# A change to a kernel

A Trainium2 kernel in raw Bass. Each change is traced through the code before it is run; then its result is given, and at the end why.

## The inputs

From the reference program:

~~~python
kernel_name = 'mk_decoder_postln_d1_seqx_r4_4b40fe'
~~~

The reference program's inputs, by name, type and shape:

~~~text
x: float32 [4, 1024, 256]
ctx_1024: float32 [4, 64, 256]
L0_attn_Wq: float32 [256, 256]
L0_attn_bq: float32 [256]
L0_attn_Wk: float32 [256, 256]
L0_attn_bk: float32 [256]
L0_attn_Wv: float32 [256, 256]
L0_attn_bv: float32 [256]
L0_attn_Wo: float32 [256, 256]
L0_attn_bo: float32 [256]
L0_xattn_Wq: float32 [256, 256]
L0_xattn_bq: float32 [256]
L0_xattn_Wkv: float32 [512, 256]
L0_xattn_bkv: float32 [512]
L0_xattn_Wo: float32 [256, 256]
L0_xattn_bo: float32 [256]
L0_ffn_ln1_w: float32 [256]
L0_ffn_ln1_b: float32 [256]
L0_ffn_w_qkv: float32 [256, 768]
L0_ffn_w_proj: float32 [256, 256]
L0_ffn_ln2_w: float32 [256]
L0_ffn_ln2_b: float32 [256]
L0_ffn_gate_w: float32 [256, 8]
L0_ffn_gate_b: float32 [8]
L0_ffn_w1: float32 [8, 256, 1024]
L0_ffn_w2: float32 [8, 1024, 256]
~~~

## The kernel

This version passes the check below. Parts that the changes do not touch are left out, as marked.

~~~python
from contextlib import ExitStack
import numpy as np
import concourse.bass as bass
from concourse import mybir
F32 = mybir.dt.float32
BF16 = mybir.dt.bfloat16
I32 = mybir.dt.int32
U32 = mybir.dt.uint32
ALU = mybir.AluOpType
ACT = mybir.ActivationFunctionType
AX = mybir.AxisListType
ds = bass.ds
B, S, D, H = 4, 1024, 256, 16
DK = D // H
P = 128
TPB = S // P
NT = B * TPB
KT = D // P
EPS = 1e-5
TOP = 8
G = B * KT
# ... lines 22 to 30 left out
def autocorrelation(nc, ctx, t, dram):
# ... lines 32 to 53 left out
    vwo = sb("vwo", [P, G, D])
# ... lines 55 to 58 left out
    corr = sb("corr", [P, G, S])
    w_sort = sb("w_sort", [P, G, S])
    uv = sb("uv", [P, 2, 256])
    m8 = sb("m8", [P, G, TOP])
    d8 = sb("d8", [P, G, TOP])
    e8 = sb("e8", [P, G, TOP])
    wsum = sb("wsum", [P, G])
    wrec = sb("wrec", [P, G])
    neg_m = sb("neg_m", [P, G])
# ... lines 68 to 72 left out
    zeroed, folded, spectrum, spectrum_T = sem("a_zeroed"), sem("a_folded"), sem("a_spectrum"), sem("a_spectrum_T")
    qk_done, qk_copied, cross_done = sem("a_qk_done"), sem("a_qk_copied"), sem("a_cross_done")
    inv_done, corr_done = sem("a_inv_done"), sem("a_corr_done")
    bo_added = sem("a_bo_added")
    v_done, v_copied, vblk_done, vwo_done, vwo_copied = (sem("a_" + n) for n in (
        "v_done", "v_copied", "vblk_done", "vwo_done", "vwo_copied"))
    tail_local, tail_counted, flag_set = sem("a_tail_local"), sem("a_tail_counted"), sem("a_flag_set")
    diffs, exps, weights, y_done = sem("a_diffs"), sem("a_exps"), sem("a_weights"), sem("a_y_done")
# ... lines 81 to 84 left out
    with nc.Block() as block:
# ... lines 86 to 108 left out
        def _(pool):
            pool.memset(ones[:, :], 1.0).then_inc(zeroed, 1)
            pool.memset(w_sort[:, :, :], 0.0).then_inc(zeroed, 1)
            pool.wait_ge(x_in, 16 * (B + 1))
            with pool.Fori(0, B) as b:
                pool.wait_ge(folded, b + 1)
                pool.tensor_tensor(X[:, ds(b * TPB, TPB), :], X[:, ds(b * TPB, TPB), :],
# ... lines 116 to 121 stand in the diff
                    mm = pe.matmul(ps[c][:, 0:B * DK], w_v[:, k, c * P:(c + 1) * P], xT16[:, k, :],
# ... lines 123 to 125 left out
            for b in range(B):
                for c in range(KT):
                    pe.matmul(ps[4 + b][:, c * D:(c + 1) * D], vblk[:, c, b, :], w_o[:, c, :],
# ... lines 129 to 135 stand in the diff
                                       start=(k == 0), stop=(k == 3))
                    mm.then_inc(spectrum, 1)
# ... lines 138 to 142 left out
                    mm.then_inc(spectrum, 1)
                pe.wait_ge(spectrum_T, 6 * (b + 1))
                pe.wait_ge(vwo_copied, B)
                for f in range(8):
# ... lines 147 to 153 left out
                    mm.then_inc(qk_done, 1)
                pe.wait_ge(cross_done, b + 2)
                for c in range(KT):
# ... lines 157 to 163 left out
                    mm.then_inc(inv_done, 1)
# ... lines 165 to 169 left out
            with pe.If(general > 0):
                pe.wait_ge(gen_weights, G)
# ... lines 172 to 183 left out
            for b in range(B):
# ... lines 185 to 187 left out
                mm.then_inc(y_done, 1)
        @block.scalar
        def _(act):
            act.wait_ge(consts_in, 16 * n_consts)
            for c in range(KT):
                act.wait_ge(v_done, c + 1)
                act.activation(vT[:, c, :], ps[c][:, 0:B * DK], ACT.Identity, bias=b_v[:, c:c + 1]).then_inc(v_copied, 1)
            for b in range(B):
                act.wait_ge(vwo_done, 2 * (b + 1))
                act.activation(vwo[:, b * KT:(b + 1) * KT, :], ps[4 + b][:, :].rearrange("p (k n) -> p k n", k=KT),
# ... lines 198 to 216 stand in the diff
            act.wait_ge(flag_set, 1)
            general = act.value_load(tail_flag[0:1, 0:1], min_val=0, max_val=P)
            with act.If(general > 0):
                for g in range(G):
                    act.wait_ge(sorted_done, g + 1)
                    act.activation(w_sort[:, g, :], w_sort[:, g, :], ACT.Exp, bias=neg_m[:, g:g + 1],
                                   accum_out=wsum[:, g:g + 1]).then_inc(gen_exps, 1)
# ... lines 224 to 229 stand in the diff
                dve.wait_ge(v_copied, c + 1)
# ... lines 231 to 235 left out
            LINKS = 9
# ... lines 237 to 249 stand in the diff
                ch.link(dve.tensor_tensor(cross[:, 4:8, :], cross[:, 4:8, :], prod[:, :, :], ALU.subtract))
# ... lines 251 to 253 left out
                dve.tensor_copy(cross[0:1, 7, :], prod[0:1, 3, :])
# ... lines 255 to 261 stand in the diff
                    dve.tensor_tensor(uv[:, 0, :], ps[2 + c][:, 0:256], prod[:, c, :], ALU.add)
                    ch.link(dve.tensor_tensor(uv[:, 1, :], prod[:, c, :], ps[2 + c][:, 0:256], ALU.subtract))
                    odd = ps[c][:, :].rearrange("p (r n) -> p r n", r=2)
                    row = corr[:, ds(b * KT + c, 1), :].rearrange("p o (a r n) -> p (o a) r n", a=2, r=2)
# ... lines 266 to 275 stand in the diff
            ch.link(dve.tensor_tensor(d8[:, :, :], m8[:, :, :], m8[:, :, 0:1].broadcast_to([P, G, TOP]), ALU.subtract))
            dve.sem_inc(diffs, 1)
# ... lines 278 to 285 left out
            ch.link(dve.tensor_tensor(w_sort[:, :, 0:TOP], e8[:, :, :],
                                      wrec[:, :].unsqueeze(2).broadcast_to([P, G, TOP]), ALU.mult))
# ... lines 288 to 290 left out
            with dve.If(general > 0):
# ... lines 292 to 294 left out
                for g in range(G):
                    with dve.Fori(0, STEPS) as i:
                        st = Chain(dve, sort_steps, 1 + g * STEPS * 2 + i * 2)
                        st.link(dve.max(cur8[:, :], corr[:, g, :]))
                        dve.tensor_copy(w_sort[:, g, ds(i * TOP, TOP)], cur8[:, :])
                        st.link(dve.match_replace(corr[:, g, :], cur8[:, :], corr[:, g, :], LOWEST))
                    dve.sem_inc(sorted_done, 1)
                for g in range(G):
                    dve.wait_ge(gen_exps, g + 1)
                    gs2 = Chain(dve, sort_steps, 1 + G * STEPS * 2 + g)
# ... lines 305 to 315 left out
            dve.sem_inc(weights, 1)
            for b in range(B):
                dve.wait_ge(y_done, b + 1)
                dve.tensor_tensor(X[:, b * TPB, :], X[:, b * TPB, :], ps[4 + b][:, 0:D], ALU.add)
def alone(eng, spare):
    eng.sem_inc(spare, 1)
# ... lines 322 to 331 left out
def cross_attention(nc, ctx, t, dram):
# ... lines 333 to 373 left out
    scores, shifted, probs, probsT, probsT_copied, pv, y_done, yT_done, yT_copied, out_done, res_done = (
        sem(n) for n in ("scores", "shifted", "probs", "probsT", "probsT_copied", "pv", "y_done", "yT_done",
                         "yT_copied", "out_done", "res_done"))
# ... lines 377 to 388 left out
    with nc.Block() as block:
        @block.sync
        def _(sp):
            for dst, src in loads:
                sp.dma_start(dst, src).then_inc(w_in, 16)
        @block.gpsimd
        def _(pool):
            pool.memset(ones_row[:, :], 1.0).then_inc(zeroed, 1)
            pool.memset(vblk[:, :, :, :, :], 0.0).then_inc(zeroed, 1)
            pool.wait_ge(zeroed, 2)
            pool.memset(vblk[0:C, :, :, 0, DK:DK + 1], 1.0).then_inc(zeroed, 1)
            pool.memset(vblk[C:2 * C, :, :, 1, DK:DK + 1], 1.0).then_inc(zeroed, 1)
            pool.wait_ge(zeroed, 4)
            with pool.Fori(0, B) as b:
                pool.wait_ge(var_done, b + 1)
                pool.tensor_tensor(rstd[:, :], mv[:, :, 1], neg_half[:, :], ALU.pow).then_inc(rstd_done, 1)
        @block.tensor
        def _(pe):
# ... lines 407 to 421 left out
            with pe.Fori(0, B) as b:
                n0 = b * TPB
                pe.wait_ge(xs_done, b + 1)
                pe.wait_ge(res_done, n0)
# ... lines 426 to 439 left out
                for s in range(TPB + 2):
                    if s < TPB:
                        if s >= 2:
                            pe.wait_ge(shifted, n0 + s - 1)
                        for c in range(KT):
                            mm = pe.matmul(ps[2 * (s % 2) + c][:, :], qT[:, c, s * P:(s + 1) * P],
                                           kblk[:, c, ds(b, 1), :].rearrange("p o n -> p (o n)"), start=True, stop=True)
                        mm.then_inc(scores, 1)
                    u = s - 1
                    if 0 <= u < TPB:
                        pe.wait_ge(probs, n0 + u + 1)
                        if u >= 1:
                            pe.wait_ge(probsT_copied, n0 + u)
                        for j in range(HP):
                            tr = pe.transpose(ps[4 + j // 4][:, j % 4 * P:(j % 4 + 1) * P],
                                              pr[:, u % 2, 2 * j:2 * j + 2, :].rearrange("p h c -> p (h c)"), ident[:, :])
# ... lines 456 to 469 stand in the diff
                                           start=True, stop=True)
                        mm.then_inc(pv, 1)
                    if 0 <= v < TPB:
                        pe.wait_ge(yT_copied, n0 + v + 1)
# ... lines 474 to 479 left out
        def _(act):
# ... lines 481 to 491 left out
            with act.Fori(0, B) as b:
                n0 = b * TPB
# ... lines 494 to 501 left out
                for s in range(TPB + 2):
                    u, v = s - 1, s - 2
                    if 0 <= u < TPB:
                        act.wait_ge(probsT, n0 + u + 1)
                        if u >= 2:
                            act.wait_ge(pv, n0 + u - 1)
                        act.activation(prT[:, u % 2, :, :], pz[:, 4:6, :].rearrange("p q (j n) -> p (q j) n", j=4),
                                       ACT.Identity).then_inc(probsT_copied, 1)
                    if 0 <= v < TPB:
                        act.wait_ge(yT_done, n0 + v + 1)
                        if v >= 2:
                            act.wait_ge(out_done, n0 + v - 1)
                        act.activation(yT[:, v % 2, :, :], ps[7][:, 0:D].rearrange("p (k n) -> p k n", k=KT),
                                       ACT.Identity).then_inc(yT_copied, 1)
                    if s < TPB:
                        act.wait_ge(shifted, n0 + s + 1)
                        act.activation(pr[:, s % 2, :, :], pr[:, s % 2, :, :], ACT.Exp,
# ... lines 519 to 524 stand in the diff
                dve.tensor_tensor(
                    kblk[:, c, :, :].rearrange("p b (h n) -> p b h n", h=8),
# ... lines 527 to 529 left out
            with dve.Fori(0, B) as b:
                n0 = b * TPB
                ch = Chain(dve, dve_steps, b * LINKS)
                tiles = X[:, ds(n0, TPB), :]
                layer_stats(dve, ch, tiles, stats, mv, spare)
                dve.sem_inc(var_done, 1)
# ... lines 536 to 540 left out
                for s in range(TPB + 2):
                    u, v = s - 1, s - 2
                    if s < TPB:
                        dve.wait_ge(scores, n0 + s + 1)
                        sc = pz[:, 2 * (s % 2):2 * (s % 2) + 2, :].rearrange("p q (h n) -> p (q h) n", h=8)
                        ch.link(dve.tensor_reduce(mx[:, s % 2, :], sc, AX.X, ALU.max))
                        if s >= 2:
                            dve.wait_ge(probsT, n0 + s - 1)
                        dve.tensor_tensor(pr[:, s % 2, :, :], sc,
                                          mx[:, s % 2, :].unsqueeze(2).broadcast_to([P, H, C]), ALU.subtract).then_inc(shifted, 1)
                    if 0 <= u < TPB:
                        dve.wait_ge(pv, n0 + u + 1)
                        o = ps[6][:, 0:H * (DK + 1)].rearrange("p (h d) -> p h d", h=H)
                        ch.link(dve.reciprocal(rec[:, u % 2, :], o[:, :, DK]))
                        if u >= 2:
                            dve.wait_ge(yT_done, n0 + u - 1)
                        dve.tensor_tensor(y[:, u % 2, :].rearrange("p (h d) -> p h d", h=H), o[:, :, 0:DK],
                                          rec[:, u % 2, :].unsqueeze(2).broadcast_to([P, H, DK]), ALU.mult).then_inc(y_done, 1)
# ... lines 559 to 565 stand in the diff
        return ctx.enter_context(nc.sbuf_tensor("sb_c_" + name, shape, dt))
    def sem(name):
# ... lines 568 to 583 left out
    qk_done, high_done, rest_done, mid_done, low_done = (sem(n) for n in (
        "qk_done", "high_done", "rest_done", "mid_done", "low_done"))
    stored = [sem("stored0"), sem("stored1")]
    v_done, v_copied = sem("v_done"), sem("v_copied")
    U = 2 * KT
    loads = [(w[:, :, :], dram["w_qkv"].rearrange("(k p) n -> p k n", p=P)),
             (ln_w[:, :], dram["ln1_w"]), (ln_b[:, :], dram["ln1_b"])]
# ... lines 591 to 596 stand in the diff
                for u in range(U):
                    dst = (dram["q_parts"], dram["k_parts"])[u // KT]
                    sp.wait_ge(high_done, U * b + u + 1)
                    sp.wait_ge(mid_done, U * b + u + 1)
                    sp.wait_ge(low_done, U * b + u + 1)
                    for i in range(3):
                        sp.dma_start(dst[i, ds(b * D + (u % KT) * P, P), :], parts[:, u % 2, i, :]).then_inc(stored[u % 2], 16)
            for q in stored:
                sp.wait_ge(q, 3 * 16 * B * U // 2)
        @block.gpsimd
        def _(pool):
            with pool.Fori(0, B) as b:
                for r in range(2):
# ... lines 610 to 617 stand in the diff
                    pool.tensor_tensor(parts[:, u % 2, 2, :], rest[:, u % 2, :], parts[:, u % 2, 1, :],
                                       ALU.subtract).then_inc(low_done, 1)
        @block.tensor
        def _(pe):
# ... lines 622 to 628 stand in the diff
                                          xs[:, n, k * P:(k + 1) * P], ident[:, :])
                    if n % 4 == 3:
                        tr.then_inc(xT_done, 1)
# ... lines 632 to 640 stand in the diff
                                           xT[:, k, h * 512:(h + 1) * 512], start=(k == 0), stop=(k == KT - 1))
                    mm.then_inc(qk_done, 1)
                for n in range(TPB // 2):
                    for r in range(2):
                        i = 2 * n + r
                        for k in range(KT):
                            mm = pe.matmul(ps[n][:, r * D:(r + 1) * D], xT[:, k, i * P:(i + 1) * P],
                                           w[:, k, 2 * D:3 * D], start=(k == 0), stop=(k == KT - 1))
# ... lines 649 to 654 stand in the diff
                    act.wait_ge(xT_done, 2 * b + h + 1)
                    for k in range(KT):
                        act.activation(xT[:, k, h * 512:(h + 1) * 512], ps[2 * h + k][:, :], ACT.Identity,
# ... lines 658 to 664 stand in the diff
                    act.wait_ge(v_done, TPB // 2 * b + n + 1)
                    act.activation(v_all[:, ds(b * H, H), 2 * n:2 * n + 2, :],
# ... lines 667 to 672 stand in the diff
                tiles = X[:, ds(b * TPB, TPB), :]
                for r in range(2):
                    layer_stats(dve, ch, tiles, stats, mv, spare)
                    dve.sem_inc(var_done, 1)
# ... lines 677 to 682 left out
                for u in range(U):
                    dve.wait_ge(high_done, U * b + u + 1)
                    if u >= 2:
                        dve.wait_ge(low_done, U * b + u - 1)
                    dve.scalar_tensor_tensor(out=rest[:, u % 2, :],
                                             in0=pz[:, 4 + 2 * (u % 2):6 + 2 * (u % 2), :].rearrange("p q n -> p (q n)"),
                                             scalar=float(DK) ** -0.5 if u < KT else 1.0, in1=parts[:, u % 2, 0, :],
                                             op0=ALU.mult, op1=ALU.subtract).then_inc(rest_done, 1)
                dve.wait_ge(low_done, U * (b + 1))
            assert ch.n == LINKS, ch.n
def self_attention(nc, ctx, t, dram):
# ... lines 694 to 717 left out
    scores2, exped, pv, y_copied, yT_done, y_stored, dve_steps = (sem(n) for n in (
        "scores2", "exped", "pv", "y_copied", "yT_done", "y_stored", "dve_steps"))
    LINKS1 = 3
    def slots(eng, body):
        for s in range(NB):
            body(s, s, s // NB, 0)
        with eng.Fori(1, HEADS // NB) as it:
            for q in range(NB):
                body(it * NB + q, q, it, None)
# ... lines 727 to 730 left out
    def turn(par, it, lag):
        return (par - lag) % NB, it + 1 - (1 if par < lag else 0)
    with nc.Block() as block:
        @block.sync
        def _(sp):
            def load(g, i):
                for dst, src, rows in ((q_s, "q_parts", ((0, 3), (0, 2), (0, 1))), (k_s, "k_parts", (0, 1, 2))):
                    at = 0
                    for n, r in zip((3, 2, 1), rows):
                        for j in range(n):
                            part = (r[0] + j) if src == "q_parts" else r
                            sp.dma_start(dst[at:at + DK, i, :], dram[src][part, ds(g * DK, DK), :]).then_inc(q_in[i], 16)
                            at += DK
            load(0, 0)
            def slot(s, par, it, edge):
# ... lines 746 to 749 left out
                if has(s, 1, edge):
                    i, _ = turn(par, it, 1)
# ... lines 752 to 757 left out
            with sp.Fori(1, HEADS // NB - 1) as it:
                for q in range(NB):
                    slot(it * NB + q, q, it, None)
# ... lines 761 to 763 left out
        def _(pool):
            pool.memset(v_s[:, :, :, DK + 1:32], 0.0).then_inc(set_up, 1)
            pool.memset(v_s[:, :, :, DK:DK + 1], 1.0).then_inc(set_up, 1)
            pool.wait_ge(set_up, 3)
            def slot(s, par, it, edge):
                if has(s, 2, edge):
                    if not (edge == 0 and s - 4 < 0):
                        pool.wait_ge(pv, TPB * (s - 3))
                    alone(pool, spare)
                    pool.tensor_copy(v_s[:, par % 2, :, 0:DK],
                                     v_all[:, ds(s - 2, 1), :, :].rearrange("p o n d -> p (o n) d")).then_inc(v_in, 1)
            slots(pool, slot)
        @block.tensor
        def _(pe):
            pe.wait_ge(set_up, 3)
            def sums(e, par2, m, edge_first):
                if m == 0 and not edge_first:
                    pe.wait_ge(y_copied, e)
# ... lines 782 to 787 left out
            def slot(s, par, it, edge):
                one, two, three = has(s, 0, edge), has(s, 2, edge), has(s, 3, edge)
                if one:
                    i, use = turn(par, it, 0)
                    pe.wait_ge(q_in[i], 12 * 16 * use)
                if two:
                    i2, use2 = turn(par, it, 2)
                for k in range(TPB):
# ... lines 796 to 828 left out
                    if k == 4 and three:
                        pe.wait_ge(y_copied, s - 2)
# ... lines 831 to 836 left out
                        tr.then_inc(yT_done, 1)
            slots(pe, slot)
        @block.scalar
        def _(act):
            def slot(s, par, it, edge):
                two, three = has(s, 2, edge), has(s, 3, edge)
                for k in range(TPB):
                    if two:
                        e = s - 2
                        for h in range(2):
                            j = 2 * k + h
                            act.wait_ge(scores2, 2 * TPB * e + j + 1)
                            if h == 0 and not (edge == 0 and s == 2 and k < 4):
                                act.wait_ge(pv, TPB * e + k - 3)
                            act.activation(pT[:, k % 4, h * 512:(h + 1) * 512], ps[3 + j % 3][:, :],
                                           ACT.Exp).then_inc(exped, 1)
                    if k == 1 and three:
                        act.wait_ge(pv, TPB * (s - 2))
                        if not (edge == 0 and s == 3):
                            act.wait_ge(yT_done, s - 3)
                        act.activation(y_raw[:, :], ps[6][:, 0:256], ACT.Identity).then_inc(y_copied, 1)
            slots(act, slot)
        @block.vector
        def _(dve):
            dve.memset(k_s[R:R + 3, :, :], 1.0).then_inc(set_up, 1)
            def slot(s, par, it, edge):
                one, three = has(s, 0, edge), has(s, 3, edge)
                for k in range(TPB):
# ... lines 865 to 869 left out
                    if k == 1 and has(s, 1, edge):
                        c = Chain(dve, dve_steps, (s - 1) * LINKS1)
                        mp = mx_parts[:, (par - 1) % 2, :, :]
                        i, use = turn(par, it, 3)
# ... lines 874 to 882 left out
                    if k == 4 and three:
                        dve.wait_ge(yT_done, s - 2)
# ... lines 885 to 887 left out
                        dve.tensor_tensor(
                            y_all[:, ds(s - 3, 1), :, :].rearrange("p o (j r) d -> p (o j) r d", j=4), yt[:, :, :, 0:DK],
# ... lines 890 to 896 left out
def gate(nc, ctx, t, dram):
# ... lines 898 to 903 left out
    E = dram["gate_w"].shape[1]
# ... lines 905 to 920 left out
    ys_done, yT_done, yT_copied, out_done, res_done = (sem(n) for n in (
        "ys_done", "yT_done", "yT_copied", "out_done", "res_done"))
    spare, x3_added = sem("spare"), sem("x3_added")
    var_done, rstd_done, zs_done, z_kept, zT_done, zT_copied, logits_done, logits_copied = (sem(n) for n in (
        "var_done", "rstd_done", "zs_done", "z_kept", "zT_done", "zT_copied", "logits_done", "logits_copied"))
# ... lines 926 to 928 left out
    with nc.Block() as block:
        @block.sync
        def _(sp):
            for dst, src in loads:
                sp.dma_start(dst, src).then_inc(w_in, 16)
            sp.wait_ge(ready, 2)
            sp.dma_start(dram["sorted"].rearrange("(j p) d -> p j d", p=P),
                         zeros[:, :].unsqueeze(1).broadcast_to([P, dram["sorted"].shape[0] // P, D])).then_inc(cleared, 16)
# ... lines 937 to 947 stand in the diff
                pool.tensor_tensor(rstd[:, :], mv[:, :, 1], neg_half[:, :], ALU.pow).then_inc(rstd_done, 1)
                pool.wait_ge(zs_done, b + 1)
                alone(pool, spare)
                pool.tensor_copy(Z[:, ds(b * TPB, TPB), :], zs[:, :, :]).then_inc(z_kept, 1)
# ... lines 952 to 962 stand in the diff
                                          ys[:, n, k * P:(k + 1) * P], ident[:, :])
# ... lines 964 to 970 stand in the diff
                                       w[:, k, :], start=(k == 0), stop=(k == KT - 1))
# ... lines 972 to 974 left out
                for n in range(TPB):
                    for k in range(KT):
                        tr = pe.transpose(ps[2 * (n // 4) + k][:, n % 4 * P:(n % 4 + 1) * P],
# ... lines 978 to 984 stand in the diff
                        mm = pe.matmul(ps[4][:, n * E:(n + 1) * E], zT[:, k, n * P:(n + 1) * P], w_gate[:, k, :],
                                       start=False, stop=(k == KT - 1))
# ... lines 987 to 996 stand in the diff
                    for k in range(KT):
                        act.activation(zT[:, k, h * 512:(h + 1) * 512], ps[2 * h + k][:, :], ACT.Identity,
                                       bias=ln_b[:, k:k + 1], scale=ln_w[:, k:k + 1]).then_inc(zT_copied, 1)
                act.wait_ge(logits_done, b + 1)
                act.activation(logits[:, ds(b * TPB, TPB), :], ps[4][:, 0:TPB * E].rearrange("p (n e) -> p n e", n=TPB),
                               ACT.Identity).then_inc(logits_copied, 1)
        @block.vector
        def _(dve):
            LINKS = 3
            with dve.Fori(0, B) as b:
                ch = Chain(dve, dve_steps, b * LINKS)
                tiles = X[:, ds(b * TPB, TPB), :]
                for n in range(TPB // 2):
                    dve.wait_ge(out_done, TPB // 2 * b + n + 1)
                    dve.tensor_tensor(x3[:, 2 * n:2 * n + 2, :], tiles[:, 2 * n:2 * n + 2, :],
                                      ps[4 + n][:, :].rearrange("p (r d) -> p r d", r=2), ALU.add).then_inc(res_done, 1)
                dve.wait_ge(res_done, TPB // 2 * (b + 1))
# ... lines 1014 to 1020 stand in the diff
                tp.then_inc(zs_done, 1)
                dve.wait_ge(x3_added, b + 1)
            assert ch.n == LINKS, ch.n
def route(nc, ctx, t, dram):
# ... lines 1025 to 1029 left out
    E = dram["gate_w"].shape[1]
    J = dram["sorted"].shape[0] // P
    before = sb("before", [P, P])
# ... lines 1033 to 1035 left out
    block_no = sb("block_no", [1, J])
# ... lines 1037 to 1048 left out
    reached = sb("reached", [1, J, E])
    owner_f = sb("owner_f", [1, J])
# ... lines 1051 to 1054 left out
    with nc.Block() as block:
        @block.sync
        def _(sp):
            for dst, src in loads:
                sp.dma_start(dst, src).then_inc(w_in, 16)
        @block.gpsimd
        def _(pool):
            pool.memset(every[:, :], 1.0).then_inc(ones_set, 1)
            pool.wait_ge(dest_done, 1)
            for n in range(NT):
                pool.indirect_dma_start(dram["sorted"], bass.IndirectOffsetOnAxis(ap=dest[:, n:n + 1], axis=0),
                                        Z[:, n, :], None).then_inc(scattered, 16)
            pool.wait_ge(scattered, 16 * NT)
        @block.tensor
        def _(pe):
            pe.wait_ge(w_in, 16 * len(loads))
            pe.wait_ge(ones_set, 1)
            pe.wait_ge(hot_done, 1)
            flat = hot[:, :, :].rearrange("p n e -> p (n e)")
            pe.matmul(ps[0][:, 0:NT * E], before[:, :], flat, start=True, stop=True).then_inc(counted, 1)
            pe.matmul(ps[1][:, 0:NT * E], every[:, :], flat, start=True, stop=True).then_inc(counted, 1)
        @block.vector
        def _(dve):
# ... lines 1078 to 1108 left out
            ch.link(dve.tensor_tensor(reached[:, :, :], blocks_until[0:1, :].unsqueeze(1).broadcast_to([1, J, E]),
                                      block_no[:, :].unsqueeze(2).broadcast_to([1, J, E]), ALU.is_le))
# ... lines 1111 to 1113 left out
def experts(nc, ctx, t, dram):
# ... lines 1115 to 1119 left out
    E, _, HID = dram["w1"].shape
    HT = HID // P
    J = dram["sorted"].shape[0] // P
    W = 3
    assert J % W == 0
# ... lines 1125 to 1135 left out
    stored = [sem(f"stored{i}") for i in range(W)]
    xT_done, xT_copied, h_done, h_copied, y_done, y_copied = (sem(n) for n in (
        "xT_done", "xT_copied", "h_done", "h_copied", "y_done", "y_copied"))
    rows = dram["sorted"].rearrange("(j p) d -> j p d", p=P)
    rows_out = dram["sorted_out"].rearrange("(j p) d -> j p d", p=P)
    with nc.Block() as block:
        @block.sync
        def _(sp):
            sp.dma_start(ln_w[:, :], dram["ln2_w"]).then_inc(ln_in, 16)
            sp.dma_start(ln_b[:, :], dram["ln2_b"]).then_inc(ln_in, 16)
            def load(j, q, first):
                if not first:
                    sp.wait_ge(xT_done, j - W + 1)
                sp.dma_start(x_in[:, q, :], rows[ds(j, 1), :, :].rearrange("o p d -> p (o d)")).then_inc(rows_in[q], 16)
                e = sp.value_load(owner[0:1, ds(j, 1)], min_val=0, max_val=E - 1)
                if not first:
                    sp.wait_ge(h_done, 2 * (j - W + 1))
                sp.dma_start(w1[:, q, :, :], dram["w1"][ds(e, 1), :, :].rearrange("o (k p) n -> p (o k) n", p=P)).then_inc(w1_in[q], 16)
            for q in range(W):
                load(q, q, True)
                if q == 0:
                    for e in range(E):
                        sp.dma_start(w2[:, e, :, :], dram["w2"][e].rearrange("(k p) n -> p k n", p=P)).then_inc(w2_in, 16)
            with sp.Fori(1, J // W) as it:
                for q in range(W):
# ... lines 1161 to 1173 stand in the diff
                pe.wait_ge(rows_in[q], 16 * (it + 1))
# ... lines 1175 to 1178 left out
            def up(j, it, q):
                pe.wait_ge(xT_copied, 2 * (j + 1))
                pe.wait_ge(w1_in[q], 16 * (it + 1))
                for m in range(HT):
# ... lines 1183 to 1185 left out
                    if m % 4 == 3:
# ... lines 1187 to 1193 stand in the diff
                    mm = pe.matmul(ps[6][:, 0:D], hT[:, q, m, :],
                                   w2[:, ds(e, 1), m, :].rearrange("p o n -> p (o n)"), start=(m == 0), stop=(m == HT - 1))
                mm.then_inc(y_done, 1)
# ... lines 1197 to 1200 left out
            with pe.Fori(0, J // W - 1) as it:
                for q in range(W):
                    j = it * W + q
                    up(j + 1, it + (q + 1) // W, (q + 1) % W)
                    turn(j + 2, it + (q + 2) // W, (q + 2) % W)
                    down(j, q)
            for q in range(W):
                j = J - W + q
                if j + 1 < J:
                    up(j + 1, J // W - 1, q + 1)
                if j + 2 < J:
                    turn(j + 2, J // W - 1, q + 2)
                down(j, q)
        @block.scalar
        def _(act):
            with act.Fori(0, J // W) as it:
                for q in range(W):
                    j = it * W + q
                    for h in range(2):
                        act.wait_ge(h_done, 2 * j + h + 1)
                        act.activation(hT[:, q, 4 * h:4 * h + 4, :], ps[2 * q + h][:, :].rearrange("p (m n) -> p m n", m=4),
# ... lines 1222 to 1227 stand in the diff
                for k in range(KT):
                    dve.tensor_scalar(xT[:, q, k, :], ps[7][:, k * P:(k + 1) * P], ln_w[:, k:k + 1], ln_b[:, k:k + 1],
# ... lines 1230 to 1236 stand in the diff
            with dve.Fori(0, J // W - 1) as it:
                for q in range(W):
                    turned(it * W + q + 2, (q + 2) % W)
                    result(it * W + q, it, q)
            for q in range(W):
                if q + 2 < W:
                    turned(J - W + q + 2, q + 2)
                result(J - W + q, J // W - 1, q)
def finish(nc, ctx, t, dram, out):
# ... lines 1246 to 1255 left out
    summed, dve_steps, var_done, rstd_done, normed, stored = (sem(n) for n in (
        "summed", "dve_steps", "var_done", "rstd_done", "normed", "stored"))
    with nc.Block() as block:
        @block.gpsimd
        def _(pool):
            for n in range(NT):
                pool.indirect_dma_start(Y[:, n, :], None, dram["sorted_out"],
                                        bass.IndirectOffsetOnAxis(ap=dest[:, n:n + 1], axis=0)).then_inc(gathered[n // TPB], 16)
            for b in range(B):
                pool.wait_ge(var_done, b + 1)
                pool.tensor_tensor(rstd[:, :], mv[:, :, 1], neg_half[:, :], ALU.pow).then_inc(rstd_done, 1)
        @block.vector
        def _(dve):
            ch = Chain(dve, dve_steps)
            for b in range(B):
                dve.wait_ge(gathered[b], 16 * TPB)
                tiles = X[:, b * TPB:(b + 1) * TPB, :]
                ch.link(dve.tensor_tensor(tiles, tiles, Y[:, b * TPB:(b + 1) * TPB, :], ALU.add))
                layer_stats(dve, ch, tiles, stats, mv, spare)
                dve.sem_inc(var_done, 1)
                dve.wait_ge(rstd_done, b + 1)
                for n in range(TPB):
                    tp = dve.tensor_scalar(tiles[:, n, :], tiles[:, n, :], mv[:, n, 0:1], rstd[:, n:n + 1],
                                           ALU.subtract, ALU.mult)
                tp.then_inc(normed, 1)
        @block.sync
        def _(sp):
            for b in range(B):
                sp.wait_ge(normed, b + 1)
                sp.dma_start(out[b].rearrange("(n p) d -> p n d", p=P), X[:, b * TPB:(b + 1) * TPB, :]).then_inc(stored, 16)
            sp.wait_ge(stored, 16 * B)
def decoder(nc, dram, out):
    E = dram["gate_w"].shape[1]
    J = B * S // P + E - 1
    dram["q_parts"] = nc.dram_tensor("q_parts", (3, B * D, S), BF16).ap()
    dram["k_parts"] = nc.dram_tensor("k_parts", (3, B * D, S), BF16).ap()
    dram["sorted"] = nc.dram_tensor("sorted", (J * P, D), F32).ap()
    dram["sorted_out"] = nc.dram_tensor("sorted_out", (J * P, D), F32).ap()
    with ExitStack() as ctx:
# ... lines 1295 to 1305 left out
            def _(sp):
                sp.dma_start(t["ident"][:, :], dram["ident"]).then_inc(ident_in, 16)
                sp.wait_ge(ident_in, 17)
            @block.vector
            def _(dve):
                dve.memset(t["neg_half"][:, :], -0.5).then_inc(ident_in, 1)
# ... lines 1312 to 1314 left out
        with ExitStack() as attention:
# ... lines 1316 to 1325 left out
            t["owner"] = attention.enter_context(nc.sbuf_tensor("owner", [1, J], I32))
# ... lines 1327 to 1349 left out
def kernel(**inputs):
# ... lines 1351 to 1357 left out
    E = f["L0_ffn_gate_w"].shape[1]
    J = B * S // P + E - 1
# ... lines 1360 to 1363 left out
    arrays = {
# ... lines 1365 to 1370 left out
        "block_no": np.arange(J, dtype=np.float32)[None],
# ... lines 1372 to 1396 left out
~~~

## The check

Each version is built for the chip and then run in the instruction-level simulator with its race detector on. The run must end, and the outputs must be finite and agree with the reference within bounds. A version can fail by a data race, a semaphore race, a deadlock, NaN or inf, wrong values, a read of memory that it has not written, or a refusal by the build. The simulator fills memory that was never written with NaN and refuses most reads of bytes that still belong to an earlier tile. The race detector takes semaphore waits and drains, with what follows from them, as order. Queue order serves between TensorE's matmuls and transposes, except in the row-tile case below; on another engine it does not order a compute instruction's write after an earlier compute instruction's read, whatever the distance. It also counts as data races, when nothing orders them, two engines on one PSUM bank and 32-partition quadrant, reads included; two matmuls from different row tiles of one tiling mode into one bank and quadrant; and two Pool instructions in which different Q7 cores both read or both write the same 16 partitions, the cores being counted from each operand's start partition. A wait on an engine's compute instruction covers its earlier compute instructions. Most reads of SBUF or PSUM bytes last written under another tensor's name are refused, padding included.

## Change 1, to the kernel above

~~~diff
--- before.py
+++ after.py
@@ -116,6 +116,9 @@
                                    bo[:, :].unsqueeze(1).broadcast_to([P, TPB, D]), ALU.add).then_inc(bo_added, 1)
         @block.tensor
         def _(pe):
+            pe.sem_inc(inv_done, 1)
+            pe.sem_inc(spectrum, 1)
+            pe.sem_inc(qk_done, 1)
             pe.wait_ge(consts_in, 16 * n_consts)
             for c in range(KT):
                 for k in range(KT):
@@ -129,7 +132,7 @@
                               start=True, stop=True).then_inc(vwo_done, 1)
             with pe.Fori(0, B) as b:
                 pe.wait_ge(folded, b + 1)
-                pe.wait_ge(corr_done, b * KT)
+                pe.wait_ge(corr_done, 1 + b * KT)
                 for c in range(KT):
                     for k in range(4):
                         mm = pe.matmul(ps[c][:, :], fold[:, k, c * P:(c + 1) * P], fwd_odd[:, k, :],
@@ -198,19 +201,19 @@
                                ACT.Identity).then_inc(vwo_copied, 1)
             act.sem_inc(qk_copied, 4)
             with act.Fori(0, B) as b:
-                act.wait_ge(qk_done, 8 * b)
+                act.wait_ge(qk_done, 1 + 8 * b)
                 for c in range(KT):
-                    act.wait_ge(spectrum, 4 * b + 2 * c + 1)
+                    act.wait_ge(spectrum, 1 + 4 * b + 2 * c + 1)
                     act.activation(xfT[:, c, :, 0:256], ps[c][:, :].rearrange("p (r n) -> p r n", r=2),
                                    ACT.Identity).then_inc(spectrum_T, 1)
-                    act.wait_ge(spectrum, 4 * b + 2 * c + 2)
+                    act.wait_ge(spectrum, 1 + 4 * b + 2 * c + 2)
                     for h in range(2):
                         act.activation(xfT[:, c, :, 256 + h * P:256 + (h + 1) * P],
                                        ps[2 + c][:, h * 256:(h + 1) * 256].rearrange("p (r n) -> p r n", r=2),
                                        ACT.Identity).then_inc(spectrum_T, 1)
                 act.wait_ge(cross_done, b + 1)
                 for f in range(8):
-                    act.wait_ge(qk_done, 8 * b + f + 1)
+                    act.wait_ge(qk_done, 1 + 8 * b + f + 1)
                     act.activation(qk[:, f, :], ps[4 + f % 4][:, :], ACT.Identity).then_inc(qk_copied, 1)
             act.wait_ge(diffs, 1)
             act.activation(e8[:, :, :], d8[:, :, :], ACT.Exp).then_inc(exps, 1)
@@ -224,6 +227,7 @@
                 act.nop()
         @block.vector
         def _(dve):
+            dve.sem_inc(corr_done, 1)
             dve.sem_inc(cross_done, 1)
             dve.wait_ge(consts_in, 16 * n_consts)
             for c in range(KT):
@@ -237,13 +241,13 @@
             with dve.Fori(0, B) as b:
                 ch = Chain(dve, dve_steps, b * LINKS)
                 lo, hi = X[:, ds(b * TPB, 4), :], X[:, ds(b * TPB + 4, 4), :]
-                dve.wait_ge(spectrum, 4 * b)
+                dve.wait_ge(spectrum, 1 + 4 * b)
                 dve.tensor_tensor(fold[:, 0:4, :], lo, hi, ALU.subtract)
                 ch.link(dve.tensor_tensor(even[:, :, :], lo, hi, ALU.add))
                 dve.tensor_tensor(fold[:, 4:6, :], even[:, 0:2, :], even[:, 2:4, :], ALU.subtract)
                 dve.tensor_tensor(fold[:, 6:8, :], even[:, 0:2, :], even[:, 2:4, :], ALU.add).then_inc(folded, 1)
                 dve.wait_ge(qk_copied, 4 + 8 * (b + 1))
-                dve.wait_ge(inv_done, KT * b)
+                dve.wait_ge(inv_done, 1 + KT * b)
                 qr, kr, qi, ki = qk[:, 0:4, 0:D], qk[:, 0:4, D:2 * D], qk[:, 4:8, 0:D], qk[:, 4:8, D:2 * D]
                 dve.tensor_tensor(cross[:, 4:8, :], qi, kr, ALU.mult)
                 ch.link(dve.tensor_tensor(prod[:, :, :], qr, ki, ALU.mult))
@@ -255,7 +259,7 @@
                 dve.tensor_tensor(cross[0:1, 3, :], qk[0:1, 3, 0:D], qk[0:1, 3, D:2 * D],
                                   ALU.mult).then_inc(cross_done, 1)
                 for c in range(KT):
-                    dve.wait_ge(inv_done, KT * b + c + 1)
+                    dve.wait_ge(inv_done, 1 + KT * b + c + 1)
                     dve.tensor_copy(prod[:, c, :], ps[2 + c][:, 256:512]).then_inc(dve_steps, 1)
                     ch.n += 1
                     dve.wait_ge(dve_steps, ch.base + ch.n)
@@ -266,10 +270,10 @@
                     dve.tensor_tensor(row[:, 0], uv[:, :, :], odd, ALU.add)
                     dve.tensor_tensor(row[:, 1], uv[:, :, :], odd, ALU.subtract).then_inc(corr_done, 1)
                     if c == 0:
-                        dve.wait_ge(corr_done, KT * b + 1)
+                        dve.wait_ge(corr_done, 1 + KT * b + 1)
             assert ch.n == LINKS, ch.n
             ch = Chain(dve, dve_steps, B * LINKS)
-            dve.wait_ge(corr_done, G)
+            dve.wait_ge(corr_done, 1 + G)
             for g in range(G):
                 last = dve.max(m8[:, g, :], corr[:, g, :])
             ch.link(last)
@@ -456,14 +460,14 @@
                         tr.then_inc(probsT, 1)
                     v = s - 2
                     if 0 <= v < TPB:
-                        pe.wait_ge(y_done, n0 + v + 1)
-                        pe.wait_ge(res_done, n0 + v)
+                        pe.wait_ge(y_done, 1 + n0 + v + 1)
+                        pe.wait_ge(res_done, 1 + n0 + v)
                         for k in range(KT):
                             tr = pe.transpose(ps[7][:, k * P:(k + 1) * P], y[:, v % 2, k * P:(k + 1) * P], ident[:, :])
                         tr.then_inc(yT_done, 1)
                     if 0 <= u < TPB:
                         pe.wait_ge(probsT_copied, n0 + u + 1)
-                        pe.wait_ge(y_done, n0 + u)
+                        pe.wait_ge(y_done, 1 + n0 + u)
                         for j in range(HP):
                             mm = pe.matmul(ps[6][:, j * VW:(j + 1) * VW], prT[:, u % 2, j, :],
                                            vblk[:, ds(b, 1), j, :, :].rearrange("p o r c -> p (o r c)"),
@@ -519,6 +523,8 @@
                                        scale=float(DK) ** -0.5).then_inc(probs, 1)
         @block.vector
         def _(dve):
+            dve.sem_inc(y_done, 1)
+            dve.sem_inc(res_done, 1)
             dve.wait_ge(w_in, 16 * len(loads))
             for c in range(KT):
                 dve.wait_ge(k_copied, c + 1)
@@ -559,7 +565,7 @@
                     if 0 <= v < TPB:
                         dve.wait_ge(out_done, n0 + v + 1)
                         dve.tensor_tensor(tiles[:, v, :], xs[:, v, :], ps[7][:, D:2 * D], ALU.add).then_inc(res_done, 1)
-                dve.wait_ge(res_done, n0 + TPB)
+                dve.wait_ge(res_done, 1 + n0 + TPB)
             assert ch.n == LINKS, ch.n
 def project_qkv(nc, ctx, t, dram):
     def sb(name, shape, dt=F32):
@@ -591,6 +597,8 @@
     with nc.Block() as block:
         @block.sync
         def _(sp):
+            for q in stored:
+                sp.sem_inc(q, 16)
             for dst, src in loads:
                 sp.dma_start(dst, src).then_inc(w_in, 16)
             with sp.Fori(0, B) as b:
@@ -610,8 +618,8 @@
                     pool.wait_ge(var_done, 2 * b + r + 1)
                     pool.tensor_tensor(rstd[:, :], mv[:, :, 1], neg_half[:, :], ALU.pow).then_inc(rstd_done, 1)
                 for u in range(U):
-                    pool.wait_ge(rest_done, U * b + u + 1)
-                    pool.wait_ge(stored[u % 2], 48 * (U // 2 * b + u // 2))
+                    pool.wait_ge(rest_done, 1 + U * b + u + 1)
+                    pool.wait_ge(stored[u % 2], 16 + 48 * (U // 2 * b + u // 2))
                     alone(pool, spare)
                     pool.tensor_copy(parts[:, u % 2, 1, :], rest[:, u % 2, :]).then_inc(mid_done, 1)
                     pool.wait_ge(mid_done, U * b + u + 1)
@@ -622,7 +630,7 @@
             pe.wait_ge(w_in, 16 * len(loads))
             with pe.Fori(0, B) as b:
                 pe.wait_ge(xs_done, 2 * (b + 1))
-                pe.wait_ge(v_copied, TPB // 2 * b)
+                pe.wait_ge(v_copied, 1 + TPB // 2 * b)
                 for n in range(TPB):
                     for k in range(KT):
                         tr = pe.transpose(ps[2 * (n // 4) + k][:, n % 4 * P:(n % 4 + 1) * P],
@@ -632,9 +640,9 @@
                 pe.wait_ge(xT_copied, 4 * (b + 1))
                 for u in range(U):
                     if u >= 2:
-                        pe.wait_ge(rest_done, U * b + u - 1)
+                        pe.wait_ge(rest_done, 1 + U * b + u - 1)
                     else:
-                        pe.wait_ge(rest_done, U * b)
+                        pe.wait_ge(rest_done, 1 + U * b)
                     for h in range(2):
                         for k in range(KT):
                             mm = pe.matmul(ps[4 + 2 * (u % 2) + h][:, :], w[:, k, u * P:(u + 1) * P],
@@ -649,6 +657,7 @@
                     mm.then_inc(v_done, 1)
         @block.scalar
         def _(act):
+            act.sem_inc(v_copied, 1)
             act.wait_ge(w_in, 16 * len(loads))
             with act.Fori(0, B) as b:
                 for h in range(2):
@@ -658,7 +667,7 @@
                                        bias=ln_b[:, k:k + 1], scale=ln_w[:, k:k + 1]).then_inc(xT_copied, 1)
                 for u in range(U):
                     act.wait_ge(qk_done, U * b + u + 1)
-                    act.wait_ge(stored[u % 2], 48 * (U // 2 * b + u // 2))
+                    act.wait_ge(stored[u % 2], 16 + 48 * (U // 2 * b + u // 2))
                     act.activation(parts[:, u % 2, 0, :], pz[:, 4 + 2 * (u % 2):6 + 2 * (u % 2), :].rearrange("p q n -> p (q n)"),
                                    ACT.Identity, scale=float(DK) ** -0.5 if u < KT else 1.0).then_inc(high_done, 1)
                 for n in range(TPB // 2):
@@ -667,6 +676,7 @@
                                    ps[n][:, :].rearrange("p (r h d) -> p h r d", r=2, h=H), ACT.Identity).then_inc(v_copied, 1)
         @block.vector
         def _(dve):
+            dve.sem_inc(rest_done, 1)
             LINKS = 6
             with dve.Fori(0, B) as b:
                 ch = Chain(dve, dve_steps, b * LINKS)
@@ -937,11 +947,12 @@
             sp.wait_ge(cleared, 16)
         @block.gpsimd
         def _(pool):
+            pool.sem_inc(z_kept, 1)
             pool.memset(ones_row[:, :], 1.0).then_inc(ready, 1)
             pool.memset(zeros[:, :], 0.0).then_inc(ready, 1)
             pool.wait_ge(ready, 2)
             with pool.Fori(0, B) as b:
-                pool.wait_ge(yT_done, 2 * b)
+                pool.wait_ge(yT_done, 1 + 2 * b)
                 alone(pool, spare)
                 pool.tensor_copy(ys[:, :, :].rearrange("p n (h d) -> p h n d", h=H), y_all[:, ds(b * H, H), :, :]).then_inc(ys_done, 1)
                 pool.wait_ge(var_done, b + 1)
@@ -952,11 +963,12 @@
                 pool.tensor_tensor(X[:, ds(b * TPB, TPB), :], X[:, ds(b * TPB, TPB), :], x3[:, :, :], ALU.add).then_inc(x3_added, 1)
         @block.tensor
         def _(pe):
+            pe.sem_inc(yT_done, 1)
             pe.wait_ge(w_in, 16 * len(loads))
             pe.wait_ge(ready, 2)
             with pe.Fori(0, B) as b:
                 pe.wait_ge(ys_done, b + 1)
-                pe.wait_ge(zT_copied, 4 * b)
+                pe.wait_ge(zT_copied, 1 + 4 * b)
                 for n in range(TPB):
                     for k in range(KT):
                         tr = pe.transpose(ps[2 * (n // 4) + k][:, n % 4 * P:(n % 4 + 1) * P],
@@ -964,7 +976,7 @@
                     if n % 4 == 3:
                         tr.then_inc(yT_done, 1)
                 pe.wait_ge(yT_copied, 2 * (b + 1))
-                pe.wait_ge(logits_copied, b)
+                pe.wait_ge(logits_copied, 1 + b)
                 for n in range(TPB):
                     for k in range(KT):
                         mm = pe.matmul(ps[4 + n // 2][:, n % 2 * D:(n % 2 + 1) * D], yT[:, k, n * P:(n + 1) * P],
@@ -978,7 +990,7 @@
                                           zs[:, n, k * P:(k + 1) * P], ident[:, :])
                     if n % 4 == 3:
                         tr.then_inc(zT_done, 1)
-                pe.wait_ge(zT_copied, 4 * (b + 1))
+                pe.wait_ge(zT_copied, 1 + 4 * (b + 1))
                 for n in range(TPB):
                     pe.matmul(ps[4][:, n * E:(n + 1) * E], ones_row[:, :], b_gate[:, :], start=True, stop=False)
                     for k in range(KT):
@@ -987,10 +999,12 @@
                 mm.then_inc(logits_done, 1)
         @block.scalar
         def _(act):
+            act.sem_inc(logits_copied, 1)
+            act.sem_inc(zT_copied, 1)
             act.wait_ge(w_in, 16 * len(loads))
             with act.Fori(0, B) as b:
                 for h in range(2):
-                    act.wait_ge(yT_done, 2 * b + h + 1)
+                    act.wait_ge(yT_done, 1 + 2 * b + h + 1)
                     act.activation(yT[:, :, h * 512:(h + 1) * 512], pz[:, 2 * h:2 * h + 2, :], ACT.Identity).then_inc(yT_copied, 1)
                 for h in range(2):
                     act.wait_ge(zT_done, 2 * b + h + 1)
@@ -1014,7 +1028,7 @@
                 layer_stats(dve, ch, x3, stats, mv, spare)
                 dve.sem_inc(var_done, 1)
                 dve.wait_ge(rstd_done, b + 1)
-                dve.wait_ge(z_kept, b)
+                dve.wait_ge(z_kept, 1 + b)
                 for n in range(TPB):
                     tp = dve.tensor_scalar(zs[:, n, :], x3[:, n, :], mv[:, n, 0:1], rstd[:, n:n + 1],
                                            ALU.subtract, ALU.mult)
@@ -1161,13 +1175,15 @@
                     load(it * W + q, q, False)
         @block.gpsimd
         def _(pool):
+            for q in stored:
+                pool.sem_inc(q, 16)
             with pool.Fori(0, J // W) as it:
                 for q in range(W):
                     j = it * W + q
-                    pool.wait_ge(y_copied, j + 1)
+                    pool.wait_ge(y_copied, 1 + j + 1)
                     pool.dma_start(rows_out[ds(j, 1), :, :].rearrange("o p d -> p (o d)"), y[:, q, :]).then_inc(stored[q], 16)
             for q in range(W):
-                pool.wait_ge(stored[q], 16 * (J // W))
+                pool.wait_ge(stored[q], 16 + 16 * (J // W))
         @block.tensor
         def _(pe):
             def turn(j, it, q):
@@ -1187,7 +1203,7 @@
                         mm.then_inc(h_done, 1)
             def down(j, q):
                 e = pe.value_load(owner[0:1, ds(j, 1)], min_val=0, max_val=E - 1)
-                pe.wait_ge(y_copied, j)
+                pe.wait_ge(y_copied, 1 + j)
                 for m in range(HT):
                     if m % 4 == 0:
                         pe.wait_ge(h_copied, 2 * j + m // 4 + 1)
@@ -1222,6 +1238,7 @@
                                        ACT.Gelu_apprx_tanh).then_inc(h_copied, 1)
         @block.vector
         def _(dve):
+            dve.sem_inc(y_copied, 1)
             dve.wait_ge(ln_in, 32)
             def turned(j, q):
                 dve.wait_ge(xT_done, j + 1)
@@ -1230,7 +1247,7 @@
                                       ALU.mult, ALU.add).then_inc(xT_copied, 1)
             def result(j, it, q):
                 dve.wait_ge(y_done, j + 1)
-                dve.wait_ge(stored[q], 16 * it)
+                dve.wait_ge(stored[q], 16 + 16 * it)
                 dve.tensor_copy(y[:, q, :], ps[6][:, 0:D]).then_inc(y_copied, 1)
             turned(0, 0)
             turned(1, 1)
~~~

### Trace

1. Hunks in order.
- autocorrelation: PE pre-adds 1 to inv_done, spectrum and qk_done; DVE pre-adds 1 to corr_done. The printed waits on them in PE, ACT and DVE gain 1.
- cross_attention: DVE pre-adds 1 to y_done and res_done. The PE waits on y_done (two) and one on res_done gain 1, as does the DVE wait closing the batch.
- project_qkv: SP pre-adds 16 to stored[0] and stored[1], ACT 1 to v_copied, DVE 1 to rest_done. The waits on stored in Pool and ACT, on v_copied in PE and on rest_done in Pool and PE move.
- gate: Pool pre-adds 1 to z_kept, PE to yT_done, ACT to logits_copied and zT_copied; waits move.
- experts: Pool pre-adds 16 to each of three stored, DVE 1 to y_copied; waits move.
No buffer, bank or shape changes. The question everywhere is whether every wait moved with its offset.

2. autocorrelation, spectrum. Each batch adds two increments in each of KT=2 trips, so 4. ACT at b=0, c=0 waits 1+0+0+1=2, which is the offset plus the first matmul group; at b=3, c=1 it waits 1+12+2+2=17, the total. DVE waits 1+4b: 1 at b=0, 13 at b=3. Consistent.

3. autocorrelation, qk_done. ACT waits 1+8b, then 1+8b+f+1. At b=0 these are 1, then 2 to 9; at b=3 they are 25, then 26 to 33, the total being 1+32. inv_done: DVE waits 1+2b before using cross, then 1+2b+c+1, so 1, 2, 3 at b=0 and 7, 8, 9 at b=3. corr_done: PE waits 1+2b, DVE waits 1+2b+1 after c=0, and 1+G=9 at the end, with 8 real increments. All are exact.

4. Can a pre-add block anything? `pe.sem_inc(...)` and `dve.sem_inc(corr_done, 1)` come first on their engines, before any wait, so the waits at value 1 are met without a cycle. The real increments on the same semaphore come from later instructions of the same engine. For inv_done and corr_done they also lie behind cross-engine waits. No different increment can meet value 1 first.

5. cross_attention, y_done. PE at v=0 waits 1+n0+1, at v=7 1+n0+8. Before the pv matmuls it waits 1+n0+u, the previous tile's read of ps[6]. With b=3, n0=24 and v=7 the value is 33, the total of 1+32. Good.

6. cross_attention, res_done. `pe.wait_ge(res_done, n0)` at the batch head did not move. At b=1 it asks for 8, which is now met after only seven real additions, so ps[7] of tile v=7 might still be in use by DVE. Is anything else in front of PE? The line above is `pe.wait_ge(xs_done, b + 1)`. The xs producer itself lies in omitted lines, but the statistics it normalises with come through `layer_stats(dve, ...)` and var_done of the next batch. DVE reaches those only after `dve.wait_ge(res_done, 1 + n0 + TPB)`, which at b=0 is 9, the full count. xs_done b+1 therefore follows the eighth addition, and the weak wait is redundant.

7. project_qkv, v_copied and rest_done. v_copied gets 4 per batch; PE waits 1+4b. rest_done gets U=4 per batch: Pool waits 1+4b+u+1, PE 1+4b+u-1 for u≥2, otherwise 1+4b. At b=1, u=0 PE wants 5, i.e. four real ones. Exact.

8. project_qkv, stored. SP issues three DMAs per u, each `.then_inc(stored[u % 2], 16)`, so each semaphore receives 2 units × 3 × 16 = 96 per batch, 384 over four batches. With `sp.sem_inc(q, 16)` the final value is 400. Pool and ACT wait 16+48*(2b+u//2): 16 at the first trip, 64 at b=0, u=2, and 352 at b=3, u=3. These are offset plus complete triples, with nothing newer in flight because the newer triple needs low_done of the unit being guarded.

9. The remaining wait on stored is the one after SP's loop: `sp.wait_ge(q, 3 * 16 * B * U // 2)` = 3·16·4·4/2 = 384. It lies between two printed hunks and is untouched. Only 384-16 = 368 must come from DMAs, i.e. 23 of 24. Which 23? For stored[0] the last triple is b=3, u=2: 16+7·48 = 352 holds once the earlier triples land, then three DMAs to k_parts parts 0, 1 and 2 are in flight together. The wait needs any two of the three.

10. Does one queue fix which two? The Trainium skill's DMA page says completion is not FIFO per issuing engine and that partial counts do not tell which bytes landed; only the full count does. So 384 can be met by different pairs of increments. One more +16 stays outstanding on each semaphore, with no later wait on it in this function. The same holds for stored[1] at b=3, u=3.

11. Could something else cover the last store? Pool's last guard on stored[1] is 352, and ACT's is the same; neither includes the last triple. The SP queue itself does not order a later DMA's read after an earlier DMA's write. The block's end is not printed in detail, but a wait on engines alone does not show that SP's last store landed if no engine has waited for that store. self_attention then reads k_parts with `dram[src][part, ds(g * DK, DK), :]`, and heads g=48 to 63 read rows 768 to 1023, those of b=3. So a data race may stand behind the semaphore fault.

12. gate. yT_done gets 2 per batch: Pool 1+2b, ACT 1+2b+h+1. zT_copied gets 4: PE 1+4b and 1+4(b+1). logits_copied: 1+b. z_kept: DVE 1+b. At b=3 they read 7, 8 and 9; 13 and 17; 4; 4. Consistent.

13. experts. y_copied: Pool 1+j+1, PE `down` 1+j. stored[q]: DVE 16+16·it, Pool's end 16+16·(J//W), the full total. Here the final wait did move, in contrast to step 9.

14. Weighing. Most offsets are matched, and the stale res_done wait is covered by xs_done. The stale SP wait of 384 is met by a choice among three concurrent DMA increments on every schedule, before the later load of k_parts can conflict. A semaphore race is forecast, with a data race on k_parts as the next most likely report.

Verdict before the run: it fails with a semaphore race (chance of passing: 5 in 100).

### Result

The version failed with a semaphore race.

~~~text
SemaphoreRace: SP (I-1862) waits for semaphore $172 c_stored0 >= 384, which can be met by SP (I-1848) (incremented it to 368), SP (I-1849) (incremented it to 384) and also by SP (I-1849) (incremented it to 384), SP (I-1850) (incremented it to 400): on hardware the wait may pass after either.
~~~

## Trying a fix

Step 9 found this fault: the stale `sp.wait_ge(q, 3 * 16 * B * U // 2)` is the message's wait on c_stored0 for 384, and I-1848 to I-1850 are the last triple, reaching 368, 384 and 400. Step 6's stale `res_done` wait is the same slip and is mended too.

~~~diff
--- before.py
+++ after.py
@@ -427,5 +427,5 @@
                 n0 = b * TPB
                 pe.wait_ge(xs_done, b + 1)
-                pe.wait_ge(res_done, n0)
+                pe.wait_ge(res_done, 1 + n0)
                 for n in range(TPB):
                     for k in range(KT):
@@ -611,5 +611,5 @@
                         sp.dma_start(dst[i, ds(b * D + (u % KT) * P, P), :], parts[:, u % 2, i, :]).then_inc(stored[u % 2], 16)
             for q in stored:
-                sp.wait_ge(q, 3 * 16 * B * U // 2)
+                sp.wait_ge(q, 16 + 3 * 16 * B * U // 2)
         @block.gpsimd
         def _(pool):
~~~

Each `stored` semaphore ends at 16 + 384 = 400, so the moved wait needs all 24 DMAs and leaves no choice among the last three. The PE wait becomes 1, 9, 17 and 25; the pre-add and the completed batches supply these, so neither wait can deadlock. No space or bank changes. The remaining risk is a stale wait in a left-out line, which the first fault may have hidden, though the other printed waits agree. Chance of passing: 93 in 100.

The patched version stopped with an error in the simulator.

~~~text
RuntimeError: Attempt to update semaphore #235 e_stored0 in software dma but it must start at 0 and instead its value is 16
~~~

### A second try, on top of the first

The first fault is gone, and another one that it hid now shows. The message names e_stored0, the `stored[0]` of `experts`, at value 16 at a software DMA's update. In `experts`, Pool runs `pool.sem_inc(q, 16)` over `stored` and then issues `pool.dma_start(rows_out[...], y[:, q, :]).then_inc(stored[q], 16)`. A DMA from the Pool queue is a software one, and its semaphore must be 0 at first use, as the Trainium skill's page "DMA: Bandwidth & Descriptors" also asks. Change 1's Pool pre-add set it off. These three semaphores must start at 0, so the pre-add goes and the two waits return to `16 * (J // W)` and `16 * it`. `project_qkv` raises its `stored` from SP, not through software DMA, and its pre-add did not stop this run.

~~~diff
--- before.py
+++ after.py
@@ -1176,6 +1176,4 @@
         @block.gpsimd
         def _(pool):
-            for q in stored:
-                pool.sem_inc(q, 16)
             with pool.Fori(0, J // W) as it:
                 for q in range(W):
@@ -1184,5 +1182,5 @@
                     pool.dma_start(rows_out[ds(j, 1), :, :].rearrange("o p d -> p (o d)"), y[:, q, :]).then_inc(stored[q], 16)
             for q in range(W):
-                pool.wait_ge(stored[q], 16 + 16 * (J // W))
+                pool.wait_ge(stored[q], 16 * (J // W))
         @block.tensor
         def _(pe):
@@ -1248,5 +1246,5 @@
             def result(j, it, q):
                 dve.wait_ge(y_done, j + 1)
-                dve.wait_ge(stored[q], 16 + 16 * it)
+                dve.wait_ge(stored[q], 16 * it)
                 dve.tensor_copy(y[:, q, :], ps[6][:, 0:D]).then_inc(y_copied, 1)
             turned(0, 0)
~~~

Each `stored[q]` of `experts` now starts at 0 and gains 16 per trip, so DVE's wait for `16 * it` covers every earlier store from that slot and Pool's last wait covers the whole total. These are the passing kernel's counts. All other pre-adds stay, with their printed waits moved. The `y_copied` pre-add is made by DVE and counts no DMA. The remaining risk is a stale wait in a left-out line of `experts` or later. Chance of passing: 93 in 100.

The patched version passed the check.

The run confirms that both faults are gone for the check; the patched version was not run on a chip. The wait for 400 cures the first. The second patch gives up one part of change 1, the offset on `stored` in `experts`. The `res_done` hunk was not tested alone. The skill page asks 0 of DMA semaphores in general, but the SP pre-add on `stored` in `project_qkv` passed the check.

## Why change 1 failed

The rule behind the first message is that, where a wait counts DMA increments, an increment which it does not count must be ordered after the wait or after the increments that the wait counted. The last three DMAs are in flight together, so the one left over is ordered after neither. The Trainium skill's DMA page agrees: completion is not FIFO per issuing engine, and only the full count shows that the data landed. In the original kernel 384 was the full total, which protected the closing wait.

The runs showed a second fault. Its rule, from the second message, is that a semaphore which a software DMA updates must start at 0. Before the change nothing printed raised the `stored` semaphores of `experts` ahead of their DMAs, and `16 * it` and `16 * (J // W)` were whole counts.

On a chip SP can go on before one store has landed. Whether bytes go bad was not run.

The trace in hindsight. Step 9 decided the first fault and holds. Step 13 counts the `stored` waits of `experts` correctly, but neither it nor step 4 asks whether a semaphore of a Pool DMA may start at 16. The first fault hid that one.

Step 6 rests on the left-out producer of `xs`. The patched version mends the stale `pe.wait_ge(res_done, n0)`, so its pass does not settle whether the weak wait was covered. Step 11's data race on `k_parts` was not reported; it rests partly on the unseen block end.

To carry over. When a change adds an initial count to a DMA semaphore, first ask whether that semaphore may start above 0: the check refuses this for one that a DMA from the Pool queue updates. Then list every wait on it, including the closing one written as a product outside the loop, and compare each with the new total. A closing wait one DMA short can be met by different pairs of the last DMAs.
